# A change to a kernel

A Trainium2 kernel in Tile for eight cores. Each change is traced through the code before it is run; then its result is given, and at the end why.

## The inputs

From the reference program:

~~~python
kernel_name = 'mk_decoder_postln_d1_seqx_r4_f95a65'
~~~

The reference program's inputs, by name, type and shape, before any split over the cores:

~~~text
x: bfloat16 [4, 512, 256]
ctx_768: bfloat16 [4, 512, 192]
L0_attn_W_qkv: bfloat16 [3072, 256]
L0_attn_W_out: bfloat16 [256, 1024]
L0_attn_b_out: bfloat16 [256]
L0_xattn_w_q: bfloat16 [256, 1024]
L0_xattn_w_k: bfloat16 [192, 1024]
L0_xattn_w_v: bfloat16 [192, 1024]
L0_xattn_w_o: bfloat16 [1024, 256]
L0_xattn_b_o: bfloat16 [256]
L0_ffn_gate_w: bfloat16 [8, 256]
L0_ffn_gate_up_proj: bfloat16 [8, 256, 512]
L0_ffn_down_proj: bfloat16 [8, 256, 256]
~~~

## The kernel

This version passes the check below. Parts that the changes do not touch are left out, as marked.

~~~python
from concourse import mybir
import concourse.bass as bass
from concourse.masks import make_identity
A = mybir.AluOpType
AF = mybir.ActivationFunctionType
AX = mybir.AxisListType
f32, f16, bf = mybir.dt.float32, mybir.dt.float16, mybir.dt.bfloat16
i32 = mybir.dt.int32
# ... lines 9 to 15 stand in the diff
        "x": (("core_a", "core_b"), None, None),
        "ctx_768": (("core_a", "core_b"), None, None),
    }
class Buf:
    def __init__(self, ap):
        self.ap, self.writer, self.readers = ap, None, []
    def __getitem__(self, k):
        return self.ap[k]
class Plan:
    def __init__(self):
        self.ops = []
    def op(self, eng, cost, fn, r=(), w=(), lag=0.0, bias=0.0, alts=()):
        deps = set()
        for b in r:
            if b.writer is not None:
                deps.add(b.writer)
        for b in w:
            if b.writer is not None:
                deps.add(b.writer)
            deps.update(b.readers)
        i = len(self.ops)
        deps.discard(i)
        self.ops.append([[(eng, cost, fn)] + list(alts), deps, lag, bias])
        for b in w:
            b.writer, b.readers = i, []
        for b in r:
            b.readers.append(i)
        return i
    def issue(self):
# ... lines 45 to 52 left out
        for i in range(n - 1, -1, -1):
            alts, _, lag, bias = self.ops[i]
# ... lines 55 to 66 left out
        while len(order) < n:
# ... lines 68 to 74 left out
            t, _, e, _, _, _ = min(cand, key=lambda q: q[0])
# ... lines 76 to 87 left out
def kernel(tc, ins, outs):
# ... lines 89 to 92 left out
    V_, S_, P_, T_ = nc.vector, nc.scalar, nc.gpsimd, nc.tensor
    with tc.sbuf_pool(name="w", bufs=1) as wp, tc.psum_pool(name="ps", bufs=1) as pp:
# ... lines 95 to 97 left out
        def W(shape, name, dt=bf):
            return wp.tile(shape, dt, name=name)
        def B(shape, name, dt=bf):
            return Buf(W(shape, name, dt))
        def parts(t, n):
            return [Buf(t[:, k]) for k in range(n)]
        class Ring:
            def __init__(self, n, shape, name, dt, pool=None):
                self.b = [Buf((pool or wp).tile(shape, dt, name=f"{name}_{k}")) for k in range(n)]
                self.k = 0
            def get(self):
                self.k += 1
                return self.b[(self.k - 1) % len(self.b)]
        xq = B([128, 2, 256], "xq"); WoT = B([128, 8, 256], "WoT"); wq = B([128, 2, 1024], "wq"); wo = B([128, 8, 256], "wo")
        gwn = B([8, 256], "gwn"); gT = B([128, 2, 8], "gT"); bo1 = B([128, 256], "bo1"); bo2 = B([128, 256], "bo2")
        ident = W([128, 128], "ident"); ident16 = W([128, 128], "ident16", f16)
        make_identity(nc, ident16[:])
        make_identity(nc, ident[:])
        mz = W([128, 1], "mz", f32); nc.gpsimd.memset(mz[:], -Z0)
        eps = W([128, 1], "eps", f32); nc.gpsimd.memset(eps[:], 1e-5)
        mh = W([128, 1], "mh", f32); nc.gpsimd.memset(mh[:], -0.5)
        onesf = W([128, 128], "onesf", f32); nc.gpsimd.memset(onesf[:], 1.0)
        bones = W([128, 2], "bones")
        nc.gpsimd.memset(bones[:], 0.0)
        nc.gpsimd.memset(bones[0:64, 0:1], 1.0)
        nc.gpsimd.memset(bones[64:128, 1:2], 1.0)
        iota8 = W([128, 8, 8], "iota8", f32)
        for k in range(8):
            nc.gpsimd.memset(iota8[:, :, k:k + 1], float(k))
        sel = W([8, 8, 128], "sel", f16)
        nc.gpsimd.tensor_copy(sel[:], ident16[0:8, 0:8].rearrange("p (a o) -> p a o", o=1).broadcast_to([8, 8, 128]))
        KT = W([128, 8, 512], "KT", f32); QT = W([128, 8, 256], "QT", f32)
        V = W([128, 4, 16, 65], "V", f16); KT2 = W([128, 8, 512], "KT2", f16); V2 = W([128, 4, 16, 65], "V2", f16)
        nc.gpsimd.memset(V[:, :, :, 64:65], 1.0)
        nc.gpsimd.memset(V2[:, :, :, 64:65], 1.0)
# ... lines 133 to 167 stand in the diff
        rPT = Ring(2, [128, 8, 128], "pTs", f16, ptpool)
        early = early_cm.__enter__()
        def E(shape, name, dt=bf):
# ... lines 171 to 188 stand in the diff
        dma(.8, wk[:, 0, :], ins["L0_xattn_w_k"][0:128, :], wk)
        dma(.4, wk[64:128, 1, :], ins["L0_xattn_w_k"][128:192, :], wk1)
        dma(.8, wv[:, 0, :], ins["L0_xattn_w_v"][0:128, :], wv)
        dma(.4, wv[64:128, 1, :], ins["L0_xattn_w_v"][128:192, :], wv1)
        dma(.4, xq[:], x[0, bass.ds(half * 256, 256), :].rearrange("(k p) d -> p k d", p=128), xq)
        dma(.2, bo1[:], ins["L0_attn_b_out"].rearrange("(o d) -> o d", o=1).broadcast_to([128, 256]), bo1)
        dma(.2, bo2[:], ins["L0_xattn_b_o"].rearrange("(o d) -> o d", o=1).broadcast_to([128, 256]), bo2)
        dma(.1, gwn[:], ins["L0_ffn_gate_w"][:, :], gwn)
        dma(1.6, wq[:], ins["L0_xattn_w_q"].rearrange("(k p) e -> p k e", p=128), wq)
        dma(1.6, wo[:], ins["L0_xattn_w_o"].rearrange("(k p) d -> p k d", p=128), wo)
        early_users = [xT, xqT, wk, wv, wk1, wv1] + cTb + list(WTb.values())
        def mms(out, pairs):
            def go():
                for k, (l, r) in enumerate(pairs):
                    T_.matmul(out, lhsT=l, rhs=r, start=k == 0, stop=k == len(pairs) - 1)
            return go
        def copy_any(dst, src, eng, r, w, n=512):
# ... lines 206 to 248 stand in the diff
            op("V", .08, lambda: V_.tensor_tensor(ry[:], rj[:].bitcast(f32), rj[:].bitcast(f32), A.mult), r=[rj], w=[ry])
            op("V", .08, lambda: V_.tensor_tensor(ry[:], ry[:], vs[:], A.mult), r=[vs], w=[ry])
            op("V", .08, lambda: V_.tensor_scalar(ry[:], ry[:], -0.5, 1.5, A.mult, A.add), w=[ry])
            op("V", .08, lambda: V_.tensor_tensor(isg[:, :, hs], ry[:], rj[:].bitcast(f32), A.mult), r=[ry, rj], w=[isgb[hg]])
            op("V", .08, lambda: V_.scalar_tensor_tensor(nbias[:, :, hs], vs[:], -Z0 / 16, isg[:, :, hs], A.mult, A.mult), r=[vs, isgb[hg]], w=[nbb[hg]])
        def project_v():
            for tk in range(4):
                for hh in range(2):
                    ps = rTS.get()
                    op("T", .45, mms(ps[:], [(xT[:, k, tk * 128:(tk + 1) * 128], WT[:, k, 2048 + hh * 512:2560 + hh * 512]) for k in range(2)]), r=[xT, WTb["v"]], w=[ps])
                    op("A", .48, lambda ps=ps, tk=tk, hh=hh: S_.activation(V[:, tk, hh * 8:(hh + 1) * 8, 0:64], ps[:].rearrange("p (a b) -> p a b", a=8), AF.Relu), r=[ps], w=[Vb[tk][hh]], alts=[("V", .6, lambda ps=ps, tk=tk, hh=hh: V_.tensor_scalar(V[:, tk, hh * 8:(hh + 1) * 8, 0:64], ps[:].rearrange("p (a b) -> p a b", a=8), 0.0, None, A.max))])
        def context_kv():
            for blk in range(8):
                ps = rTS.get()
                op("T", .45, mms(ps[:], [(wk[:, 0, blk * 128:(blk + 1) * 128], cT[:, 0, :]), (wk[64:128, 1, blk * 128:(blk + 1) * 128], cT[64:128, 1, :])]), r=[wk, wk1] + cTb, w=[ps])
                copy_any(KT2[:, blk, :], ps[:], "A", [ps], [KT2b[blk]])
            for tk in range(4):
                for hh in range(2):
                    ps = rTS.get()
                    op("T", .45, mms(ps[:], [(cT[:, 0, tk * 128:(tk + 1) * 128], wv[:, 0, hh * 512:(hh + 1) * 512]), (cT[64:128, 1, tk * 128:(tk + 1) * 128], wv[64:128, 1, hh * 512:(hh + 1) * 512])]), r=[wv, wv1] + cTb, w=[ps])
                    copy_any(V2[:, tk, hh * 8:(hh + 1) * 8, 0:64], ps[:].rearrange("p (a b) -> p a b", a=8), "A", [ps], [V2b[tk][hh]])
            pg = rTS.get()
            pgb = pg.ap[:].bitcast(bf)
            def gt():
                for k in range(2):
                    T_.transpose(pgb[:, k * 8:(k + 1) * 8], gwn[:, k * 128:(k + 1) * 128], ident[0:8, 0:8])
            op("T", .1, gt, r=[gwn], w=[pg])
            op("V", .08, lambda: V_.tensor_copy(gT[:], pgb[:, 0:16].rearrange("p (a b) -> p a b", a=2)), r=[pg], w=[gT])
        def load_late():
            def go():
                early_cm.__exit__(None, None, None)
                late_box["cm"] = tc.sbuf_pool(name="late", bufs=1, reuse_waits="tile")
                late = late_box["cm"].__enter__()
                late_box["gup"] = late.tile([128, 8, 2, 512], bf, name="gup"); late_box["dwn"] = late.tile([128, 8, 2, 256], bf, name="dwn")
                nc.sync.dma_start(out=late_box["gup"][:], in_=ins["L0_ffn_gate_up_proj"].rearrange("e (k p) q -> p e k q", p=128))
                nc.sync.dma_start(out=late_box["dwn"][:], in_=ins["L0_ffn_down_proj"].rearrange("e (k p) q -> p e k q", p=128))
            op("D", 9.5, go, r=early_users, w=early_users + [moe_w], lag=1.7)
# ... lines 286 to 293 stand in the diff
                        hp = slice(o_ * 64, o_ * 64 + 64)
                        T_.matmul(ss[o_][:], lhsT=QT[hp, blk, isl], rhs=KT[hp, blk, :], start=True, stop=True)
# ... lines 296 to 302 stand in the diff
                       alts=[("A", .71, lambda T=T, S=S, sc=sc: S_.activation(T[:], S[:], AF.Identity, bias=mz[:], scale=sc)),
                             ("V", .4, lambda T=T, S=S, sc=sc: V_.tensor_scalar(T[:], S[:], sc, -Z0, A.mult, A.add))])
        thr_of = {}
        def search(it, hg):
            t = dp = g = None
            get = lambda n: sm[hg][n].get()
# ... lines 309 to 319 stand in the diff
                            extra = []
                        else:
                            extra.append(ex)
                    d = get("d"); t = get("t")
                    vop(lambda cs=cs, d=d: V_.tensor_scalar(d[:], cs[:], 0.5, 256 - 46.5, A.mult, A.add), [cs] + extra, d)
# ... lines 325 to 337 stand in the diff
                for hh in range(ND):
                    M = (rMb if last else rM)[hg].get()
                    T = T16[hg][hh]
                    if p == 0:
                        op("V", .202, lambda M=M, T=T: V_.tensor_scalar(M[:], T[:], 0.0, None, A.is_ge), r=[T], w=[M])
                    elif not last:
                        op("V", .263, lambda M=M, T=T, t=t, hh=hh: V_.tensor_scalar(M[:], T[:], t[:, hh:hh + 1], None, A.is_ge), r=[T, t], w=[M])
                    else:
                        op("V", .263, lambda M=M, T=T, t=t, hh=hh: V_.tensor_scalar(M[:], T[:], t[:, hh:hh + 1], -BIG, A.is_ge, A.mult), r=[T, t], w=[M])
                    idn = ident if last else ident16
                    op("T", .29, mms(cnt[:, hh, :], [(idn[:], M[:, k * 64:(k + 1) * 64]) for k in range(8)]), r=[M], w=[countb[hg][hh]])
                    if last:
                        Y = rY[hg].get()
# ... lines 351 to 358 stand in the diff
                vop(lambda c=c, d=d: V_.tensor_scalar(d[:], c[:], 46.5, None, A.subtract), [c], d)
                if p == 0:
                    t = get("t")
                    vop(lambda c=c, t=t: V_.tensor_scalar(t[:], c[:], 46.5, GAIN, A.subtract, A.mult), [c], t)
                else:
                    aw = get("aw"); dm = get("dm"); u = get("u"); pr = get("pr"); fl = get("fl"); gn = get("gn"); tn = get("t")
                    vop(lambda pr=pr, d=d, dp=dp: V_.tensor_tensor(pr[:], d[:], dp[:], A.mult), [d, dp], pr)
                    vop(lambda aw=aw, d=d: V_.tensor_tensor(aw[:], d[:], d[:], A.mult), [d], aw)
                    if p == 1:
                        vop(lambda fl=fl, pr=pr: V_.tensor_scalar(fl[:], pr[:], 0.0, -0.4 * GAIN, A.is_lt, A.mult), [pr], fl)
                        vop(lambda gn=gn, fl=fl: V_.tensor_scalar(gn[:], fl[:], GAIN, None, A.add), [fl], gn)
                    else:
                        vop(lambda fl=fl, pr=pr: V_.tensor_scalar(fl[:], pr[:], 0.0, -0.4, A.is_lt, A.mult), [pr], fl)
                        vop(lambda gn=gn, fl=fl, g=g: V_.scalar_tensor_tensor(gn[:], fl[:], 1.0, g[:], A.add, A.mult), [fl, g], gn)
                    vop(lambda dm=dm, aw=aw, d=d: V_.scalar_tensor_tensor(dm[:], aw[:], 16.0, d[:], A.is_gt, A.mult), [aw, d], dm)
                    vop(lambda u=u, dm=dm, gn=gn: V_.tensor_tensor(u[:], dm[:], gn[:], A.mult), [dm, gn], u)
                    vop(lambda tn=tn, t=t, u=u: V_.tensor_tensor(tn[:], t[:], u[:], A.add), [t, u], tn)
                    t = tn; g = gn
# ... lines 377 to 391 stand in the diff
                    p = rP.get()
                if hh % 2:
                    op("V", .663, lambda p=p, S=S, e=e, hh=hh: V_.scalar_tensor_tensor(p[:, hh % 2, :], S[:], th[:, hh:hh + 1], e[:], A.is_ge, A.mult), r=[S, th, e], w=[p])
                else:
                    mk = rMK.get()
                    op("V", .396, lambda mk=mk, S=S, hh=hh: V_.tensor_scalar(mk[:], S[:], th[:, hh:hh + 1], None, A.is_ge), r=[S, th], w=[mk])
                    op("P", 1.11, lambda p=p, mk=mk, e=e, hh=hh: P_.tensor_tensor(p[:, hh % 2, :], mk[:], e[:], A.mult), r=[mk, e], w=[p])
                if hh % 2 == 0:
# ... lines 400 to 431 stand in the diff
                tb[name] = Ring(n, shape, "t_" + name, dt)
            return tb[name].get()
        def transpose_cols(src, srcb, n, eng="A"):
            pt = rTS.get()
            ptv = pt.ap[:].bitcast(f16)
            def go():
                for k in range(n):
                    T_.transpose(ptv[:, k * 128:(k + 1) * 128], src[:, k * 128:(k + 1) * 128], ident16[:])
            op("T", .065 * n, go, r=srcb, w=[pt])
            dst = tl([128, n, 128], f"tc{n}", f16, 1 if n == 8 else 3)
            dv, sv = dst[:], ptv[:, 0:n * 128].rearrange("p (a b) -> p a b", a=n)
            op("A", .05 + n * .1075, lambda: S_.copy(dv, sv), r=[pt], w=[dst], alts=[("V", .07 + n * .066, lambda: V_.tensor_copy(dv, sv))])
            return dst
        def layernorm(r, o, o16=None):
            st = tl([128, 6], "st"); mv = tl([128, 2], "mv"); rs = tl([128, 1], "rs")
            op("V", .33, lambda: V_.bn_stats(st[:], r[:]), r=[r], w=[st])
            op("V", .08, lambda: V_.bn_aggr(mv[:], st[:]), r=[st], w=[mv])
            op("P", .15, lambda: P_.tensor_tensor(rs[:], mv[:, 1:2], eps[:], A.add), r=[mv], w=[rs])
            op("P", .5, lambda: P_.tensor_tensor(rs[:], rs[:], mh[:], A.pow), w=[rs])
            for d in ([o16] if o16 else []) + [o]:
                op("V", .33, lambda d=d: V_.tensor_scalar(d[:], r[:], mv[:, 0:1], rs[:], A.subtract, A.mult), r=[r, mv, rs], w=[d])
        def proj(w_, w, resid, name):
            po = rTO.get()
            ot = OTt[w_]
            op("T", 8 * .115, mms(po[:, 0:256], [(ot[:, k, :], w[:, k, :]) for k in range(8)]), r=OTb[w_] + [w], w=[po])
            r = tl([128, 256], name)
            op("V", .34, lambda: V_.tensor_tensor(r[:], po[:, 0:256], resid[:], A.add), r=[po, resid], w=[r])
            return r
        def tail(it):
            xb = tl([128, 256], "xb")
            op("P", .63, lambda: P_.tensor_tensor(xb[:], xq[:, it, :], bo1[:], A.add), r=[xq, bo1], w=[xb])
            r1 = proj(0, WoT, xb, "r1")
            x1 = tl([128, 256], "x1")
            x1b = tl([128, 256], "x1b", f16)
            layernorm(r1, x1, x1b)
            xr = tl([128, 256], "xr")
            op("P", .63, lambda: P_.tensor_tensor(xr[:], x1[:], bo2[:], A.add), r=[x1, bo2], w=[xr])
            x1T = transpose_cols(x1b.ap, [x1b], 2)
            Q2 = tl([128, 8, 128], "Q2", f16); q2b = tl_parts.setdefault("Q2", [Buf(None), Buf(None)])
            for b4 in range(2):
                ps = rTS.get()
                def q2mm(ps=ps, b4=b4):
                    for b in range(4):
                        blk = b4 * 4 + b
# ... lines 476 to 482 stand in the diff
                def s2(s=s, h=h, hp=hp):
                    for j in range(4):
                        T_.matmul(s[:, j * 128:(j + 1) * 128], lhsT=KT2[hp, h // 2, j * 128:(j + 1) * 128], rhs=Q2[hp, h // 2, :], start=True, stop=True)
# ... lines 486 to 497 stand in the diff
            layernorm(r2, x2, x2b)
            x2l = tl([128, 256], "x2l", f16)
            op("V", .33, lambda: V_.tensor_tensor(x2l[:], x2[:], x2b[:], A.subtract), r=[x2, x2b], w=[x2l])
            x2T = transpose_cols(x2b.ap, [x2b], 2)
            x2lT = transpose_cols(x2l.ap, [x2l], 2)
            pr_ = rTO.get()
            op("T", .15, mms(pr_[:, 0:8], [(a_[:, k, :], gT[:, k, :]) for a_ in (x2T, x2lT) for k in range(2)]), r=[x2T, x2lT, gT], w=[pr_])
            t8 = tl([128, 8], "t8"); nm = tl([128, 1], "nm"); pe = tl([128, 8], "pe"); z = tl([128, 1], "z")
            rt = tl([128, 8], "rt"); den = tl([128, 1], "den"); rt16 = tl([128, 8], "rt16", f16)
            def vop(fn, r, w):
                op("V", .077, fn, r=r, w=[w])
            vop(lambda: V_.max(t8[:], pr_[:, 0:8]), [pr_], t8)
            vop(lambda: V_.tensor_scalar(nm[:], t8[:, 0:1], -1.0, None, A.mult), [t8], nm)
            op("A", .3, lambda: S_.activation(pe[:], pr_[:, 0:8], AF.Exp, bias=nm[:], accum_out=z[:]), r=[pr_, nm], w=[pe, z])
            vop(lambda: V_.scalar_tensor_tensor(rt[:], pr_[:, 0:8], t8[:, 1:2], pe[:], A.is_ge, A.mult), [pr_, t8, pe], rt)
            vop(lambda: V_.tensor_reduce(den[:], rt[:], AX.X, A.add), [rt], den)
            vop(lambda: V_.scalar_tensor_tensor(z[:], z[:], 1e-9, den[:], A.mult, A.add), [den], z)
            vop(lambda: V_.scalar_tensor_tensor(den[:], z[:], 1e-9, den[:], A.mult, A.add), [z], den)
            vop(lambda: V_.reciprocal(den[:], den[:]), [], den)
            vop(lambda: V_.tensor_scalar(rt16[:], rt[:], den[:], 0.5, A.mult, A.mult), [rt, den], rt16)
# ... lines 518 to 520 left out
            op("V", .15, lambda: V_.tensor_copy(rT[:], ptr.ap[:].bitcast(f16)[0:8, 0:128]), r=[ptr], w=[rT])
            R = tl([128, 8, 128], "R", f16); rb = tl_parts.setdefault("R", [Buf(None), Buf(None)])
# ... lines 523 to 530 left out
            for e_ in range(8):
                xs = tl([128, 2, 128], "xs", f16, 3)
                op("P", .63, lambda xs=xs, e_=e_: P_.tensor_tensor(xs[:], x2T[:], R[:, e_:e_ + 1, :].broadcast_to([128, 2, 128]), A.mult), r=[x2T, rb[e_ // 4]], w=[xs],
                   alts=[("V", .2, lambda xs=xs, e_=e_: V_.tensor_tensor(xs[:], x2T[:], R[:, e_:e_ + 1, :].broadcast_to([128, 2, 128]), A.mult))])
                ps = rTS.get()
                def gu(ps=ps, e_=e_, b0=0, rhs=x2T):
                    gup = late_box["gup"]
                    for b in range(b0, b0 + 2):
                        mms(ps[:, b * 128:(b + 1) * 128], [(gup[:, e_, k, b * 128:(b + 1) * 128], rhs[:, k, :]) for k in range(2)])()
                gb = Buf(None); ub = Buf(None)
                op("T", .26, gu, r=[x2T, moe_w], w=[ps, gb])
                op("T", .26, lambda gu=gu, xs=xs: gu(b0=2, rhs=xs), r=[xs, moe_w, gb], w=[ub])
                th = tl([128, 256], "th", f32, 2)
                op("A", .265, lambda th=th, ps=ps: S_.activation(th[:], ps[:, 0:256], AF.Tanh, scale=0.5), r=[ps, gb], w=[th])
                hg = tl([128, 256], "hg", f16, 2)
                op("V", .335, lambda hg=hg, th=th, ps=ps: V_.scalar_tensor_tensor(hg[:], th[:], 1.0, ps[:, 0:256], A.add, A.mult), r=[th, ps], w=[hg])
                hh = tl([128, 2, 128], "hh", f16, 2)
                op("V", .335, lambda hg=hg, hh=hh, ps=ps: V_.tensor_tensor(hh[:], hg[:].rearrange("p (a b) -> p a b", a=2), ps[:, 256:512].rearrange("p (a b) -> p a b", a=2), A.mult), r=[hg, ps, ub], w=[hh])
                def dn(hh=hh, e_=e_):
                    for k in range(2):
                        T_.matmul(pd[:, 0:256], lhsT=hh[:, k, :], rhs=late_box["dwn"][:, e_, k, :], start=e_ == 0 and k == 0, stop=e_ == 7 and k == 1)
                op("T", .24, dn, r=[hh, moe_w], w=[pd])
            acc = tl([128, 256], "acc")
            op("V", .34, lambda: V_.tensor_tensor(acc[:], pd[:, 0:256], x2[:], A.add), r=[pd, x2], w=[acc])
# ... lines 555 to 580 stand in the diff
            psn = [0]
            banks = [b_.ap for r_ in (rS, rTS, rO, rTO) for b_ in r_.b]
            def bank():
                psn[0] += 1
                return banks[psn[0] % 4]
            def ps_s(dt=f32, n=512):
                return bank()[:, 0:n]
            def ps_t(dt=bf, n=1024):
                return bank()[:].bitcast(dt)
            def ps_o(n=512):
                psn[0] += 1
                return banks[4 + psn[0] % 2][:, 0:n]
            def evict(dst, src):
                nc.scalar.copy(dst, src)
            class sb:
                wide_ = [b_.ap for g_ in S32 for b_ in g_]
                half_ = [b_.ap for g_ in T16 for b_ in g_]
# ... lines 598 to 609 left out
                def tile(cls, shape, dt, name, tag=None, bufs=1):
                    n = 1
                    for q_ in shape[1:]:
                        n *= q_
                    if name not in cls.held:
                        cls.held[name] = [0, [cls.place(n, dt) for _ in range(2 if name == "tc2" else 1)]]
                    h_ = cls.held[name]
                    h_[0] += 1
                    v_ = h_[1][h_[0] % len(h_[1])]
                    return v_ if len(shape) == 2 else v_.rearrange("p (a b) -> p a b", a=shape[1])
            def transpose_cols(src, n):
                pt = ps_t(f16)
# ... lines 622 to 635 left out
            def norm_heads(O, po, h0):
                rc = sb.tile([128, 4, 1], f32, name="rc")
                nc.vector.reciprocal(rc[:], po[:, :, 64:65])
                nc.vector.tensor_tensor(O[:, h0 * 64:(h0 + 4) * 64].rearrange("p (a b) -> p a b", a=4), po[:, :, 0:64], rc[:].broadcast_to([128, 4, 64]), A.mult)
            def proj(O, w, resid):
                OT = transpose_cols(O, 8)
                po = ps_o(256)
# ... lines 643 to 647 left out
            for it in range(2):
# ... lines 649 to 651 left out
                O = sb.tile([128, 1024], f16, name="O")
                for h in range(16):
# ... lines 654 to 657 left out
                    sg = sb.tile([128, 512], f32, name="sg")
                    nc.scalar.copy(sf[:], s[:])
                    m8 = sb.tile([128, 7, 8], f32, name="m8")
# ... lines 661 to 672 left out
                    pT = transpose_cols(p, 4)
                    if h % 4 == 0:
                        po = ps_o(260).rearrange("p (a b) -> p a b", a=4)
# ... lines 676 to 687 left out
                for b4 in range(2):
                    ps = ps_s()
                    for b in range(4):
                        blk = b4 * 4 + b
# ... lines 692 to 694 left out
                O2 = sb.tile([128, 1024], f16, name="O2")
                for h in range(16):
# ... lines 697 to 704 left out
                    pT = transpose_cols(e, 4)
                    if h % 4 == 0:
                        po = ps_o(260).rearrange("p (a b) -> p a b", a=4)
# ... lines 708 to 749 left out
                    hg = sb.tile([128, 256], f32, name="hg")
                    nc.vector.scalar_tensor_tensor(hg[:], th[:], 1.0, ps[:, 0:256], A.add, A.mult)
                    hh = sb.tile([128, 2, 128], f16, name="hh")
# ... lines 753 to 762 left out
        for c0, lo, hi in ((0, -0.5, 7.5), (32, 2.0 ** -15, 0.125), (64, 1e-30, 1e30)):
            op("V", .1, lambda c0=c0, lo=lo: V_.tensor_scalar(ok[:, c0:c0 + 32], chk[:, c0:c0 + 32], lo, None, A.is_ge), r=chk_users, w=[okb])
            op("V", .1, lambda c0=c0, hi=hi: V_.scalar_tensor_tensor(ok[:, c0:c0 + 32], chk[:, c0:c0 + 32], hi, ok[:, c0:c0 + 32], A.is_le, A.mult), r=chk_users, w=[okb])
        pf = rO.get()
        op("T", .2, lambda: T_.matmul(pf[0:1, 0:96], lhsT=onesf[:, 0:1], rhs=ok[:], start=True, stop=True), r=[okb], w=[pf])
        op("V", .2, lambda: V_.tensor_reduce(fsum[:], pf[0:1, 0:96], AX.X, A.add), r=[pf], w=[fsum])
        op("V", .1, lambda: V_.tensor_scalar(flag[:, 0:1], fsum[:], 128 * 96 - 0.5, None, A.is_lt), r=[fsum], w=[flag])
# ... lines 770 to 776 left out
        with tc.sbuf_pool(name="ev", bufs=1) as evp:
            every = evp.tile([128, 2, 8, 256], bf, name="every")
            with tc.collective(replica_groups=[list(range(8))], shared_outs=[every[:]], sems=1) as cc:
                (recv,) = cc.sems
                for it in range(2):
                    cc.remote_dma_broadcast_einops(every[:, it], yt[it][:], remote_sem=recv, repeat="R p f -> S p R f")
# ... lines 783 to 785 left out
~~~

## The check

Each version is built for the chip and then run in the instruction-level simulator with its race detector on. The run must end, and the outputs must be finite and agree with the reference within bounds. A version can fail by a data race, a semaphore race, a deadlock, NaN or inf, wrong values, a read of memory that it has not written, or a refusal by the build. The simulator fills memory that was never written with NaN and refuses most reads of bytes that still belong to an earlier tile. Tile gives a tile its slot at its first write; tiles of one tag take their slots in the order in which the code first writes them, while other ready work may be reordered; a deadlock over slots is found when the kernel is built. The race detector takes semaphore waits and drains, with what follows from them, as order. Queue order serves between TensorE's matmuls and transposes, except in the row-tile case below; on another engine it does not order a compute instruction's write after an earlier compute instruction's read, whatever the distance. It also counts as data races, when nothing orders them, two engines on one PSUM bank and 32-partition quadrant, reads included; two matmuls from different row tiles of one tiling mode into one bank and quadrant; and two Pool instructions in which different Q7 cores both read or both write the same 16 partitions, the cores being counted from each operand's start partition. A wait on an engine's compute instruction covers its earlier compute instructions. Most reads of SBUF or PSUM bytes last written under another tensor's name are refused, padding included.

## Change 1, to the kernel above

~~~diff
--- before.py
+++ after.py
@@ -9,7 +9,8 @@
 Z0 = 1.3316
 GAIN = 1.0 / 88
 NPASS = 7
-ACT_HEADS = 2
+GROUPS = ((0, 6), (6, 6), (12, 4))
+ACT_HEADS = (2, 2, 1)
 BIG = 2.0 ** 100
 def input_shard_spec():
     return {
@@ -133,35 +134,35 @@
         KTb = parts(KT, 8); QTb = parts(QT, 8); KT2b = parts(KT2, 8)
         Vb = [[Buf(None) for _ in range(2)] for _ in range(4)]; V2b = [[Buf(None) for _ in range(2)] for _ in range(4)]
         krhs = W([128, 8, 2], "krhs", f32); nc.gpsimd.memset(krhs[:], 0.0)
-        rS = Ring(2, [128, 512], "pS", f32, pp)
-        counts = [pp.tile([128, 8, 64], f32, name=f"cnt{k}") for k in range(2)]
+        rS = Ring(3, [128, 512], "pS", f32, pp)
+        counts = [pp.tile([128, 8, 64], f32, name=f"cnt{k}") for k in range(3)]
         countb = [parts(c, 8) for c in counts]
-        rTS = Ring(2, [128, 512], "pT", f32, pp)
+        rTS = rS
         rO = Ring(1, [128, 512], "pO", f32, pp)
         rTO = Ring(1, [128, 512], "pTO", f32, pp)
-        S32 = [[B([128, 512], f"S32_{g}_{k}", f32) for k in range(8)] for g in range(2)]
-        T16 = [[B([128, 512], f"T16_{g}_{k}", f16) for k in range(8)] for g in range(2)]
-        rM = [Ring(3, [128, 512], f"M{g}", f16) for g in range(2)]
-        rMb = [Ring(2, [128, 512], f"Mb{g}", bf) for g in range(2)]
-        rY = [Ring(1, [128, 512], f"Y{g}", f32) for g in range(2)]
-        rE = [Ring(2, [128, 512], f"e{g}", f16) for g in range(2)]
+        NG = len(GROUPS)
+        S32 = [[B([128, 512], f"S32_{g}_{k}", f32) for k in range(GROUPS[g][1])] for g in range(NG)]
+        T16 = [[B([128, 512], f"T16_{g}_{k}", f16) for k in range(GROUPS[g][1])] for g in range(NG)]
+        rM = [Ring(2, [128, 512], f"M{g}", f16) for g in range(NG)]
+        rMb = [Ring(2, [128, 512], f"Mb{g}", bf) for g in range(NG)]
+        rY = [Ring(1, [128, 512], f"Y{g}", f32) for g in range(NG)]
+        rE = [Ring(2, [128, 512], f"e{g}", f16) for g in range(NG)]
         rMK = Ring(2, [128, 512], "mk", f16)
         rJ = Ring(1, [128, 512], "junk", f16)
         rP = Ring(2, [128, 2, 512], "p", f16)
-        Ob = [[Buf(None) for _ in range(4)] for _ in range(2)]
-        Ot = [W([128, 1024], f"O_{k}", f16) for k in range(2)]
+        rOb = [Ring(2, [128, 128], f"O{k}", f16) for k in range(2)]
         rE2 = Ring(3, [128, 4, 128], "e2", bf)
-        sm = [{n: Ring(3, [128, 8], f"{n}{g}", f32) for n in ("c", "d", "t", "aw", "dm", "u", "pr", "fl", "gn", "nt", "sg")} for g in range(2)]
-        m8 = [W([128, 8, 8], f"m8_{g}", f32) for g in range(2)]; m8b = [parts(m, 8) for m in m8]
-        oh = [B([128, 8, 8], f"oh_{g}", f32) for g in range(2)]
-        thr = [Ring(2, [128, 8], f"thr{g}", f32) for g in range(2)]
+        sm = [{n: Ring(3, [128, GROUPS[g][1]], f"{n}{g}", f32) for n in ("c", "d", "t", "aw", "dm", "u", "pr", "fl", "gn", "nt", "sg")} for g in range(NG)]
+        m8 = [W([128, GROUPS[g][1], 8], f"m8_{g}", f32) for g in range(NG)]; m8b = [parts(m8[g], GROUPS[g][1]) for g in range(NG)]
+        oh = [B([128, GROUPS[g][1], 8], f"oh_{g}", f32) for g in range(NG)]
+        thr = [Ring(2, [128, GROUPS[g][1]], f"thr{g}", f32) for g in range(NG)]
         chk = W([128, 96], "chk", f32)
-        qi = [[Buf(chk[:, (it * 2 + g) * 8:(it * 2 + g) * 8 + 8]) for g in range(2)] for it in range(2)]
+        qi = [[Buf(chk[:, it * 16 + h0:it * 16 + h0 + n]) for h0, n in GROUPS] for it in range(2)]
         rcs = [[Buf(chk[:, 32 + w_ * 32 + it * 16:48 + w_ * 32 + it * 16]) for it in range(2)] for w_ in range(2)]
         chk_users = [b_ for l_ in qi for b_ in l_]
-        k2s = [B([128, 8], f"k2s{g}", f32) for g in range(2)]
-        isg = W([128, 2, 16], "isg", f32); isgb = [Buf(None), Buf(None)]
-        nbias = W([128, 2, 16], "nbias", f32); nbb = [Buf(None), Buf(None)]
+        k2s = [B([128, GROUPS[g][1]], f"k2s{g}", f32) for g in range(NG)]
+        isg = W([128, 2, 16], "isg", f32); isgb = [Buf(None) for _ in GROUPS]
+        nbias = W([128, 2, 16], "nbias", f32); nbb = [Buf(None) for _ in GROUPS]
         yt = [B([128, 256], f"y{it}") for it in range(2)]
         ptp = tc.sbuf_pool(name="ptp", bufs=1)
         ptpool = ptp.__enter__()
@@ -171,18 +172,18 @@
             return Buf(early.tile(shape, dt, name=name))
         xT = E([128, 2, 512], "xT"); xqT = E([128, 2, 256], "xqT"); cT = E([128, 2, 512], "cT"); cTb = [Buf(None), Buf(None)]
         WT = early.tile([128, 2, 3072], bf, name="WT")
-        WTb = {n: Buf(None) for n in ("k0", "q0", "k1", "q1", "v")}
+        WTb = {n: Buf(None) for n in ("k0", "q0", "k1", "q1", "k2", "q2", "v")}
         wk = E([128, 2, 1024], "wk"); wv = E([128, 2, 1024], "wv"); wk1 = Buf(None); wv1 = Buf(None)
         Wqkv = ins["L0_attn_W_qkv"]
         def dma(cost, out, in_, w, tr=False):
             f = nc.sync.dma_start_transpose if tr else nc.sync.dma_start
             op("D", cost, lambda: f(out=out, in_=in_), w=[w], lag=1.7, bias=1000.0)
         def wt(n, a, b):
-            dma(1.2 if b - a == 512 else 2.1, WT[:, :, a:b], Wqkv[a:b, :], WTb[n], True)
+            dma(.3 + (b - a) * .00175, WT[:, :, a:b], Wqkv[a:b, :], WTb[n], True)
         dma(1.2, xT[:], x[0, :, :], xT, True)
-        wt("k0", 1024, 1536)
+        wt("k0", 1024, 1408)
         dma(1.1, xqT[:], x[0, bass.ds(half * 256, 256), :], xqT, True)
-        wt("q0", 0, 512); wt("k1", 1536, 2048); wt("q1", 512, 1024); wt("v", 2048, 3072)
+        wt("q0", 0, 384); wt("k1", 1408, 1792); wt("q1", 384, 768); wt("k2", 1792, 2048); wt("q2", 768, 1024); wt("v", 2048, 3072)
         for k in range(2):
             dma(1.1, cT[:, k, :], ctx[0, :, k * 64:k * 64 + 128], cTb[k], True)
         dma(1.9, WoT[:], ins["L0_attn_W_out"][:, :], WoT, True)
@@ -206,43 +207,46 @@
             op("A", .05 + n * .84e-3, lambda: S_.copy(dst, src), r=r, w=w, alts=[("V", .07 + n * 1.04e-3, lambda: V_.tensor_copy(dst, src))])
         def project_qk(hg):
             kn, qn = WTb[f"k{hg}"], WTb[f"q{hg}"]
-            bs = slice(hg * 4, hg * 4 + 4)
+            h0, nh = GROUPS[hg]
+            b0, nb = h0 // 2, nh // 2
+            bs = slice(b0, b0 + nb)
             q2 = S32[hg][0]; kk = S32[hg][1]
             q2v = q2.ap[:].bitcast(bf).rearrange("p (a b) -> p a b", a=4)
-            kkv = kk.ap[:, 0:256].rearrange("p (a b) -> p a b", a=4)
-            for b in range(4):
-                blk = hg * 4 + b
+            kkv = kk.ap[:, 0:nb * 64].rearrange("p (a b) -> p a b", a=nb)
+            for b in range(nb):
+                blk = b0 + b
                 ps = rS.get()
                 op("T", .45, mms(ps[:], [(WT[:, k, 1024 + blk * 128:1152 + blk * 128], xT[:, k, :]) for k in range(2)]), r=[kn, xT], w=[ps])
-                copy_any(KT[:, blk, :], ps[:], "AV"[b % 2], [ps], [KTb[blk]])
-            op("A", .3, lambda: S_.activation(kkv, KT[:, bs, 0:64], AF.Square), r=KTb[hg * 4:hg * 4 + 4], w=[kk])
-            for b2 in range(2):
+                copy_any(KT[:, blk, :], ps[:], "A", [ps], [KTb[blk]])
+            op("A", .3, lambda: S_.activation(kkv, KT[:, bs, 0:64], AF.Square), r=KTb[bs], w=[kk])
+            for b2 in range(0, nb, 2):
                 ps = rTS.get()
-                def qmm(ps=ps, b2=b2):
-                    for h in range(2):
-                        blk = hg * 4 + b2 * 2 + h
+                m = min(2, nb - b2)
+                def qmm(ps=ps, b2=b2, m=m):
+                    for h in range(m):
+                        blk = b0 + b2 + h
                         mms(ps[:, h * 256:(h + 1) * 256], [(WT[:, k, blk * 128:(blk + 1) * 128], xqT[:, k, :]) for k in range(2)])()
-                op("T", .45, qmm, r=[qn, xqT], w=[ps])
-                pv = ps[:].rearrange("p (a b) -> p a b", a=2)
-                b0 = hg * 4 + b2 * 2
-                op("A", .48, lambda pv=pv, b2=b2: S_.activation(q2v[:, b2 * 2:b2 * 2 + 2, :], pv, AF.Square), r=[ps], w=[q2])
-                copy_any(QT[:, b0:b0 + 2, :], pv, "V", [ps], QTb[b0:b0 + 2])
+                op("T", .23 * m, qmm, r=[qn, xqT], w=[ps])
+                pv = ps[:, 0:m * 256].rearrange("p (a b) -> p a b", a=m)
+                op("A", .05 + m * .22, lambda pv=pv, b2=b2, m=m: S_.activation(q2v[:, b2:b2 + m, :], pv, AF.Square), r=[ps], w=[q2])
+                copy_any(QT[:, b0 + b2:b0 + b2 + m, :], pv, "V", [ps], QTb[b0 + b2:b0 + b2 + m], 256 * m)
             kr = Buf(None)
-            op("V", .33, lambda: V_.tensor_reduce(krhs[0:64, bs, 0], kkv[0:64], AX.X, A.add), r=[kk], w=[kr])
-            op("V", .33, lambda: V_.tensor_reduce(krhs[64:128, bs, 1], kkv[64:128], AX.X, A.add), r=[kk], w=[kr])
+            op("V", .1 + .065 * nb, lambda: V_.tensor_reduce(krhs[0:64, bs, 0], kkv[0:64], AX.X, A.add), r=[kk], w=[kr])
+            op("V", .1 + .065 * nb, lambda: V_.tensor_reduce(krhs[64:128, bs, 1], kkv[64:128], AX.X, A.add), r=[kk], w=[kr])
             pk = rTO.get()
             def stat():
-                T_.matmul(pk[:, 0:8], lhsT=onesf[:], rhs=krhs[:, bs, :].rearrange("p a b -> p (a b)"), start=True, stop=True)
+                T_.matmul(pk[:, 0:nh], lhsT=onesf[:], rhs=krhs[:, bs, :].rearrange("p a b -> p (a b)"), start=True, stop=True)
                 for it in range(2):
-                    for b in range(4):
-                        T_.matmul(pk[:, 8 + it * 8 + b * 2:10 + it * 8 + b * 2], lhsT=q2v[:, b, it * 128:(it + 1) * 128], rhs=bones[:], start=True, stop=True)
+                    for b in range(nb):
+                        c_ = 8 + it * 8 + b * 2
+                        T_.matmul(pk[:, c_:c_ + 2], lhsT=q2v[:, b, it * 128:(it + 1) * 128], rhs=bones[:], start=True, stop=True)
             op("T", .7, stat, r=[kr, q2], w=[pk])
             ks = k2s[hg]
-            vs = B([128, 2, 8], f"vs{hg}", f32); ri = B([128, 2, 8], f"ri{hg}", i32); rj = B([128, 2, 8], f"rj{hg}", i32); ry = B([128, 2, 8], f"ry{hg}", f32)
-            hs = slice(hg * 8, hg * 8 + 8)
-            op("V", .08, lambda: V_.tensor_scalar(ks[:], pk[:, 0:8], 1.0 / 4096, 1e-20, A.mult, A.add), r=[pk], w=[ks])
+            vs = B([128, 2, nh], f"vs{hg}", f32); ri = B([128, 2, nh], f"ri{hg}", i32); rj = B([128, 2, nh], f"rj{hg}", i32); ry = B([128, 2, nh], f"ry{hg}", f32)
+            hs = slice(h0, h0 + nh)
+            op("V", .08, lambda: V_.tensor_scalar(ks[:], pk[:, 0:nh], 1.0 / 4096, 1e-20, A.mult, A.add), r=[pk], w=[ks])
             for it in range(2):
-                op("V", .08, lambda it=it: V_.tensor_tensor(vs[:, it, :], pk[:, 8 + it * 8:16 + it * 8], ks[:], A.mult), r=[pk, ks], w=[vs])
+                op("V", .08, lambda it=it: V_.tensor_tensor(vs[:, it, :], pk[:, 8 + it * 8:8 + it * 8 + nh], ks[:], A.mult), r=[pk, ks], w=[vs])
             op("V", .08, lambda: V_.tensor_scalar(vs[:], vs[:], 1e-20, None, A.add), w=[vs])
             op("V", .08, lambda: V_.tensor_scalar(ri[:], vs[:].bitcast(i32), 1, None, A.logical_shift_right), r=[vs], w=[ri])
             op("V", .08, lambda: V_.tensor_scalar(rj[:], ri[:], -1.0, 1597463007.0, A.mult, A.add), r=[ri], w=[rj])
@@ -286,8 +290,8 @@
         moe_w = Buf(None)
         def prep(it, hg):
             isl = slice(it * 128, (it + 1) * 128)
-            for h2 in range(4):
-                blk = hg * 4 + h2
+            for h2 in range(GROUPS[hg][1] // 2):
+                blk = GROUPS[hg][0] // 2 + h2
                 ss = [rS.get(), rS.get()]
                 def smm(ss=ss, blk=blk):
                     for o_ in range(2):
@@ -296,7 +300,7 @@
                 op("T", 1.07, smm, r=[QTb[blk], KTb[blk]], w=ss)
                 for o_ in range(2):
                     hh = h2 * 2 + o_
-                    h = hg * 8 + hh
+                    h = GROUPS[hg][0] + hh
                     copy_any(S32[hg][hh][:], ss[o_][:], "A", [ss[o_]], [S32[hg][hh]])
                     T, S, sc = T16[hg][hh], S32[hg][hh], isg[:, it, h:h + 1]
                     op("P", .66, lambda T=T, S=S, sc=sc: P_.tensor_scalar(T[:], S[:], sc, -Z0, A.mult, A.add), r=[S, isgb[hg]], w=[T],
@@ -309,11 +313,12 @@
             def vop(fn, r, w):
                 op("V", .077, fn, r=r, w=[w])
             cnt = counts[hg]
+            NH = GROUPS[hg][1]
             for p in range(NPASS):
                 last = p == NPASS - 1
                 if p == 0 and it == 1:
                     cs = get("c")
-                    for hh in range(8):
+                    for hh in range(NH):
                         j = rJ.get(); T = T16[hg][hh]
                         op("A", .71, lambda j=j, T=T, hh=hh, cs=cs: S_.activation(j[:], T[:], AF.Sign, accum_out=cs[:, hh:hh + 1]), r=[T], w=[j, cs] if hh == 0 else [j, (ex := Buf(None))])
                         if hh == 0:
@@ -325,13 +330,13 @@
                     vop(lambda t=t, d=d: V_.tensor_scalar(t[:], d[:], GAIN, None, A.mult), [d], t)
                     dp = d
                     continue
-                ND = 8 - ACT_HEADS if 0 < p and not last else 8
+                ND = NH - ACT_HEADS[hg] if 0 < p and not last else NH
                 c = get("c")
                 cx = []
-                if ND < 8:
+                if ND < NH:
                     nt = get("nt"); sg_ = get("sg")
                     vop(lambda nt=nt, t=t: V_.tensor_scalar(nt[:], t[:], -1.0, None, A.mult), [t], nt)
-                    for hh in range(ND, 8):
+                    for hh in range(ND, NH):
                         j = rJ.get(); T = T16[hg][hh]; ex = Buf(None)
                         op("A", .8, lambda j=j, T=T, hh=hh, nt=nt, sg_=sg_: S_.activation(j[:], T[:], AF.Sign, bias=nt[:, hh:hh + 1], accum_out=sg_[:, hh:hh + 1]), r=[T, nt], w=[j, sg_ if hh == ND else ex])
                         cx.append(sg_ if hh == ND else ex)
@@ -351,8 +356,8 @@
                         op("P", 1.11, lambda Y=Y, M=M, hh=hh: P_.tensor_tensor(Y[:], S32[hg][hh][:], M[:], A.add), r=[S32[hg][hh], M], w=[Y])
                         op("V", .602, lambda Y=Y, hh=hh: V_.max(m8[hg][:, hh, :], Y[:]), r=[Y], w=[m8b[hg][hh]])
                 op("V", .075 * ND, lambda c=c, ND=ND: V_.tensor_reduce(c[:, 0:ND], cnt[:, 0:ND, :], AX.X, A.add), r=countb[hg][0:ND], w=[c])
-                if ND < 8:
-                    vop(lambda c=c, sg_=sg_, ND=ND: V_.tensor_scalar(c[:, ND:8], sg_[:, ND:8], 0.5, 256.0, A.mult, A.add), cx, c)
+                if ND < NH:
+                    vop(lambda c=c, sg_=sg_, ND=ND: V_.tensor_scalar(c[:, ND:NH], sg_[:, ND:NH], 0.5, 256.0, A.mult, A.add), cx, c)
                 if last:
                     break
                 d = get("d")
@@ -377,15 +382,14 @@
                 dp = d
             q = qi[it][hg]; o8 = oh[hg]; th = thr[hg].get()
             vop(lambda: V_.tensor_scalar(q[:], c[:], 1.0 / BIG, 50.0, A.mult, A.add), [c], q)
-            op("V", .13, lambda: V_.tensor_tensor(o8[:], iota8[:], q[:].rearrange("p (a o) -> p a o", o=1).broadcast_to([128, 8, 8]), A.is_equal), r=[q], w=[o8])
+            op("V", .13, lambda: V_.tensor_tensor(o8[:], iota8[:, 0:NH, :], q[:].rearrange("p (a o) -> p a o", o=1).broadcast_to([128, NH, 8]), A.is_equal), r=[q], w=[o8])
             op("V", .13, lambda: V_.tensor_tensor(o8[:], o8[:], m8[hg][:], A.mult), r=m8b[hg], w=[o8])
             op("V", .13, lambda: V_.tensor_reduce(th[:], o8[:], AX.X, A.add), r=[o8], w=[th])
             thr_of[it, hg] = th
         def attend(it, hg):
             th = thr_of[it, hg]
-            po = None
-            for hh in range(8):
-                h = hg * 8 + hh
+            for hh in range(GROUPS[hg][1]):
+                h = GROUPS[hg][0] + hh
                 e = rE[hg].get(); S = S32[hg][hh]
                 op("A", .613, lambda e=e, S=S, h=h: S_.activation(e[:], S[:], AF.Exp, bias=nbias[:, it, h:h + 1], scale=1.0 / 16), r=[S, nbb[hg]], w=[e])
                 if hh % 2 == 0:
@@ -400,32 +404,29 @@
                     continue
                 pT = rPT.get()
                 op("D", 1.2, lambda p=p, pT=pT: nc.sync.dma_start_transpose(out=pT[:], in_=p[:].rearrange("p a b -> p (a b)")), r=[p], w=[pT], lag=1.7)
-                for h in (h - 1, h):
-                    if h % 4 == 0:
-                        po = rO.get()
-                    pov = po.ap[:, 0:260].rearrange("p (a b) -> p a b", a=4)
-                    op("T", .16, mms(pov[:, h % 4, :], [(pT[:, (h % 2) * 4 + j, :], V[:, j, h, :]) for j in range(4)]), r=[pT] + [Vb[j][hg] for j in range(4)], w=[po])
-                    if h % 4 == 3:
-                        norm_heads(it, 0, Ot[it], pov, po, h - 3, Ob[it][h // 4])
-        def norm_heads(it, w_, O, pov, po, h0, ob):
+                po = rO.get()
+                pov = po.ap[:, 0:130].rearrange("p (a b) -> p a b", a=2)
+                def av(pov=pov, pT=pT, h=h):
+                    for k in range(2):
+                        mms(pov[:, k, :], [(pT[:, k * 4 + j, :], V[:, j, h - 1 + k, :]) for j in range(4)])()
+                op("T", .32, av, r=[pT] + [Vb[j][h // 8] for j in range(4)], w=[po])
+                norm_heads(it, 0, pov, po, h - 1)
+        def norm_heads(it, w_, pov, po, h0):
             c0 = 32 + w_ * 32 + it * 16 + h0
             rc = Buf(None)
             chk_users.append(rc)
-            rcv = chk[:, c0:c0 + 4].rearrange("p (a o) -> p a o", o=1)
-            op("V", .09, lambda: V_.reciprocal(rcv, pov[:, :, 64:65]), r=[po], w=[rc])
-            op("V", .34, lambda: V_.tensor_tensor(O[:, h0 * 64:(h0 + 4) * 64].rearrange("p (a b) -> p a b", a=4), pov[:, :, 0:64], rcv.broadcast_to([128, 4, 64]), A.mult), r=[po, rc], w=[ob])
+            rcv = chk[:, c0:c0 + 2].rearrange("p (a o) -> p a o", o=1)
+            ob = rOb[w_].get()
+            op("V", .08, lambda: V_.reciprocal(rcv, pov[:, :, 64:65]), r=[po], w=[rc])
+            op("V", .21, lambda: V_.tensor_tensor(ob[:].rearrange("p (a b) -> p a b", a=2), pov[:, :, 0:64], rcv.broadcast_to([128, 2, 64]), A.mult), r=[po, rc], w=[ob])
             ot, otb = OTt[w_], OTb[w_]
-            k0 = h0 // 2
             pt = rTS.get()
-            ptv = pt.ap[:].bitcast(f16)
-            def go():
-                for k in range(2):
-                    T_.transpose(ptv[:, k * 128:(k + 1) * 128], O[:, (k0 + k) * 128:(k0 + k + 1) * 128], ident16[:])
-            op("T", .13, go, r=[ob], w=[pt])
-            dv, sv = ot[:, k0:k0 + 2, :], ptv[:, 0:256].rearrange("p (a b) -> p a b", a=2)
-            op("A", .265, lambda: S_.copy(dv, sv), r=[pt], w=[otb[h0 // 4]], alts=[("V", .2, lambda: V_.tensor_copy(dv, sv))])
+            ptv = pt.ap[:].bitcast(f16)[:, 0:128]
+            op("T", .07, lambda: T_.transpose(ptv, ob[:], ident16[:]), r=[ob], w=[pt])
+            dv = ot[:, h0 // 2, :]
+            op("A", .16, lambda: S_.copy(dv, ptv), r=[pt], w=[otb[h0 // 2]], alts=[("V", .14, lambda: V_.tensor_copy(dv, ptv))])
         OTt = [W([128, 8, 128], f"OT{k}", f16) for k in range(2)]
-        OTb = [[Buf(None) for _ in range(4)] for _ in range(2)]
+        OTb = [[Buf(None) for _ in range(8)] for _ in range(2)]
         tb = {}
         def tl(shape, name, dt=f32, n=1):
             if name not in tb:
@@ -476,7 +477,6 @@
                         mms(ps[:, b * 128:(b + 1) * 128], [(wq[:, k, blk * 128:(blk + 1) * 128], x1T[:, k, :]) for k in range(2)])()
                 op("T", .5, q2mm, r=[wq, x1T], w=[ps])
                 copy_any(Q2[:, b4 * 4:b4 * 4 + 4, :], ps[:].rearrange("p (a b) -> p a b", a=4), "AV"[b4], [ps], [q2b[b4]])
-            O2 = tl([128, 1024], "O2", f16); o2b = tl_parts.setdefault("O2", [Buf(None) for _ in range(4)])
             for h in range(16):
                 hp = slice((h % 2) * 64, (h % 2) * 64 + 64)
                 s = rTS.get()
@@ -486,12 +486,12 @@
                 op("T", .24, s2, r=[KT2b[h // 2], q2b[h // 8]], w=[s])
                 e = rE2.get()
                 op("A", .478, lambda e=e, s=s: S_.activation(e[:], s[:].rearrange("p (a b) -> p a b", a=4), AF.Exp, scale=1.0 / 8), r=[s], w=[e])
-                if h % 4 == 0:
+                if h % 2 == 0:
                     po = rTO.get()
-                pov = po.ap[:, 0:260].rearrange("p (a b) -> p a b", a=4)
-                op("T", .16, mms(pov[:, h % 4, :], [(e[:, j, :], V2[:, j, h, :]) for j in range(4)]), r=[e] + [V2b[j][h // 8] for j in range(4)], w=[po])
-                if h % 4 == 3:
-                    norm_heads(it, 1, O2, pov, po, h - 3, o2b[h // 4])
+                pov = po.ap[:, 0:130].rearrange("p (a b) -> p a b", a=2)
+                op("T", .16, mms(pov[:, h % 2, :], [(e[:, j, :], V2[:, j, h, :]) for j in range(4)]), r=[e] + [V2b[j][h // 8] for j in range(4)], w=[po])
+                if h % 2:
+                    norm_heads(it, 1, pov, po, h - 1)
             r2 = proj(1, wo, xr, "r2")
             x2 = tl([128, 256], "x2")
             x2b = tl([128, 256], "x2b", f16)
@@ -555,26 +555,34 @@
             layernorm(acc, yt[it])
         tl_parts = {}
         wide = Ring(0, None, None, None)
-        wide.b = rTS.b + rS.b
-        project_qk(0)
-        prep(0, 0)
-        project_qk(1)
-        prep(0, 1)
+        wideo = Ring(0, None, None, None)
+        def widen():
+            extra = []
+            for g in range(NG):
+                b_ = Buf(counts[g][:].rearrange("p a b -> p (a b)"))
+                b_.readers = sorted({i_ for c_ in countb[g] for i_ in c_.readers + [c_.writer] if i_ is not None})
+                extra.append(b_)
+            wide.b = rS.b + extra[0:2]
+            wideo.b = rTO.b + extra[2:3]
+        for g in range(NG):
+            project_qk(g)
+            prep(0, g)
         project_v()
-        search(0, 0)
-        search(0, 1)
-        attend(0, 0)
-        prep(1, 0)
-        attend(0, 1)
-        prep(1, 1)
+        for g in range(NG):
+            search(0, g)
+        for g in range(NG):
+            attend(0, g)
+            prep(1, g)
         context_kv()
         load_late()
         tail(0)
-        search(1, 0)
-        search(1, 1)
-        attend(1, 0)
-        attend(1, 1)
+        for g in range(NG):
+            search(1, g)
+        for g in range(NG):
+            attend(1, g)
+        widen()
         rTS = wide
+        rTO = wideo
         tail(1)
         def exact():
             gup, dwn = late_box["gup"], late_box["dwn"]
~~~

### Trace

1. Hunks in order.
 - Constants: `GROUPS = ((0, 6), (6, 6), (12, 4))`, `ACT_HEADS` per group.
 - Allocation: `rS` goes 2 to 3 banks, `counts` 2 to 3, and `rTS = rS`. The rings `rM`, `rMb`, `rY`, `rE`, `sm`, `thr` exist per three groups. `Ot` becomes `rOb`; `qi`, `isgb`, `nbb` are regrouped.
 - Loads: `WT`'s q and k columns are loaded in 384/384/256-column pieces.
 - `project_qk`: block counts 3, 3, 2, with statistics columns to match.
 - `prep`, `search`: head counts from `GROUPS`.
 - `attend`, `norm_heads`: pairs of heads, `po` 130 columns wide, `OTb` of 8. `tail` drops `O2`.
 - Schedule: loops over groups, then `widen()`, and then `rTS` and `rTO` are rebound.

2. PSUM count. `rS` 3, `counts` 3 (8*64*4 = 2048 bytes, one bank each), `rO` 1, `rTO` 1. That is 8 banks of 8, and `rTS` adds none.

3. Does `prep` with three banks put two row tiles in one bank? Pairs go (0,1), (2,0), (1,2). Each `smm` writes partitions 0-63 operands to one bank and 64-127 operands to the other. Reuse of bank 0 for the other row tile comes after the `copy_any` that reads it, and `w=ss` carries that dependence. The ACT read stands between them under Tile's same-bank tracking.

4. `project_qk`. Group 0: b0=0, nb=3. The K loop runs blk 0, 1, 2. The Q loop gives b2=0 with m=2 and b2=2 with m=1. `q2v` is 4*256 bf16 = 2048 bytes, exactly one S32 tile, and 3 slices are used. Group 1: blk 3..5, columns 384:768, matching `wt("q1", 384, 768)`; K columns 1408:1792 match. Group 2: blk 6, 7, columns 768:1024 and 1792:2048. `stat` writes pk 0:nh, 8:8+nh and 16:16+nh. The reads `pk[:, 8 + it * 8:8 + it * 8 + nh]` stay inside the written columns.

5. `search`. For hg=0, ND is 6 at p=0, 4 at p 1..5 and 6 at the last. ACT fills `sg_[:, 4:6]`, and `c[:, ND:NH]` takes 4:6. For hg=2, NH=4 and ND=3, so column 3 comes from ACT. `iota8[:, 0:NH, :]` matches `oh`. `chk` columns for `qi` are 0:6, 6:12, 12:16 and 16:22, 22:28, 28:32, so all 32 `qi` columns are written.

6. `attend`. Heads h-1 and h sit in one half of 8, so `Vb[j][h // 8]` covers both. The first pair of group 1 is (6,7), half 0; its last pair is (10,11), half 1. `pT[:, k * 4 + j, :]` matches the p layout. `ob` is 128 f16 columns, transposed to `ot[:, h0 // 2, :]`, k = 0..7. `proj` reads all eight `OTb` entries. Could `ob` be overwritten before its transpose? The ring Buf has the transpose as a reader, so that closes.

7. `widen`. Each extra Buf gets as readers all readers and writers of its eight `countb` entries, after all three `search(1, *)` calls. An operation that writes it therefore follows them in the plan. The AP from `rearrange` accepts `[:]` and `bitcast`. `rTO` becomes two banks, used only in `tail(1)`.

8. `exact`. `banks` now starts S0, S1, S2, S0, and 4, 5 are S1, S2, so `ps_o` aliases `bank()`. Before, the list was S0, S1, T0, T1, S0, S1, with an aliasing too. Whether the flag opens this path is decided by `chk`; in-range data leaves the flag at 0. The guard lines are left out. It is no failure for ordinary inputs as far as the print shows.

9. SBUF space per partition, in bytes, each tile padded to 32. Change first: rMb +2048, rY +2048, rE +2048, Ot to rOb -3072, O2 -2048. That leaves +1024. `sm`: 33 tiles of 32, 32 and 32 (24, 24 and 16 padded) against 33*64, +1056. thr +64, k2s +32, vs/ri/rj/ry +128. Total growth 2304.

10. Is there room? Constants and weights: xq 1024, WoT, wq, wo 12288, gwn 512, gT 32, bo1, bo2 1024, identities 512, mz/eps/mh 96, onesf 512, bones 32, iota8 256, sel 2048, KT 16384, QT 8192, V 8320, KT2 8192, V2 8320, krhs 64: 67808. S32 32768 and T16 16384: 116960. rM, rMb, rY, rE 4*6144: 141536. rMK 2048, rJ 1024, rP 4096, rOb 1024, rE2 3072: 152800. sm 3168, m8 and oh 1024, thr 192, chk 384, k2s 96, isg and nbias 256, yt 1024, vs group 640, OT 4096: 163680.

11. `tl` tiles: tc2 1536, st/mv/rs 96, xb, r1, x1, xr, r2, x2, acc 7168, x1b, x2b, x2l 1536, Q2 2048, seven router tiles 224, R 2048, xs 1536, th 2048, hg 1024, hh 1024. That is 20288, giving 183968. `ptp` has 4096: 188064. `early` has xT 2048, xqT 1024, cT 2048, WT 12288, wk and wv 8192 = 25600: 213664. `w`, `ptp` and `early` are open together. The late pool, 24576, takes the place of `early`.

12. The limit: the Trainium skill's SBUF page gives 224 KiB active less a 16 KiB descriptor scratch, about 208 KiB. The sum exceeds it by about 800, before `rT`, `ok`, `fsum` and `flag`, whose allocations are left out (about 256 + 384 + 64). With them it is 214368. The earlier kernel by the same count is 212064, under the limit by about 750. The counts agree with a version that built, and growth of 2304 does not fit in that.

13. What could undo that? Without the 32-byte padding, the total falls by roughly 1.6 KB to near 212.7 KB, which would just fit. Padding is how the allocator is described, so the sum with it stands, with thin margin.

14. Weighing. Order, PSUM sharing, indices and values close in steps 3 to 7; the `exact` aliasing is dormant. The one finding is space, met at build on every schedule. The forecast is that the allocator will find no room for the three groups' rings beside `early`. The remaining doubt is the small margin.

Verdict before the run: the build refuses it (chance of passing: 46 in 100).

### Result

The version deadlocked.

~~~text
concourse.bass_interp.DeadlockException: Deadlock detected!
Tile e2_0_222 (needed by I-2301, InstActivation from kernel.py::488) is waiting for a slot of tag 'e2_0' (without tag= or offset=, a tile's tag is its name) of pool 'w' (bufs=1); all of that tag's slots are held by e2_0_211.
If the tiles on a line above must be live at the same time, raise bufs= for their tag or give some of them another tag.
Core 0, ins I-2307, InstActivation from kernel.py::341 deadlocked waiting for instruction I-2301, InstActivation from kernel.py::488 to start in instruction I-2307
Core 0, ins I-2333, InstMatmult from kernel.py::204 deadlocked waiting for instruction I-2301, InstActivation from kernel.py::488 to complete in instruction I-2333
Core 0, ins I-2334, InstMatmult from kernel.py::204 deadlocked waiting for instruction I-2301, InstActivation from kernel.py::488 to complete in instruction I-2334
Core 0, ins I-2334, InstMatmult from kernel.py::204 deadlocked waiting for instruction I-2333, InstMatmult from kernel.py::204 to start in instruction I-2334
Core 0, ins I-2335, InstMatmult from kernel.py::204 deadlocked waiting for instruction I-2334, InstMatmult from kernel.py::204 to start in instruction I-2335
Core 0, ins I-2338, InstActivation from kernel.py::488 deadlocked waiting for instruction I-2307, InstActivation from kernel.py::341 to start in instruction I-2338
Core 0, ins I-2339, InstMatmult from kernel.py::485 deadlocked waiting for instruction I-230
~~~

## Trying a fix

The message's two tiles come from different rings. `rE = [Ring(2, [128, 512], f"e{g}", f16) ...]` reaches g = 2 with the change and names its tiles `e2_0` and `e2_1`; `rE2 = Ring(3, [128, 4, 128], "e2", bf)` makes the same names. One name is one tag with one slot. Eleven tiles lie between 211 and 222, as the allocations between them count. `e2_0_211` is first written by `attend(0, 2)` and needed again by `attend(1, 2)`; line 488, the exp in `tail(0)`, wants the slot before that. Line 341, a Sign activation of `search`, queues behind it. A repair can give distinct names. Two more distinct tiles would raise step 12's true demand by 2048 bytes, so one ring of three, `e`, serves all groups. No other printed ring names clash.

~~~diff
--- before.py
+++ after.py
@@ -147,5 +147,5 @@
         rMb = [Ring(2, [128, 512], f"Mb{g}", bf) for g in range(NG)]
         rY = [Ring(1, [128, 512], f"Y{g}", f32) for g in range(NG)]
-        rE = [Ring(2, [128, 512], f"e{g}", f16) for g in range(NG)]
+        rE = [Ring(3, [128, 512], "e", f16)] * NG
         rMK = Ring(2, [128, 512], "mk", f16)
         rJ = Ring(1, [128, 512], "junk", f16)
~~~

Every tile in these rings now has its own tag, and Plan orders each reuse after its readers. The six tiles counted for `rE` become three, so step 12's 214368 bytes fall to 211296, below the 212064 counted for the kernel that built. Sharing adds only edges from earlier planned uses to later ones. The risks are the left-out allocations and any race that the deadlock hid, chiefly on the shared `rS` banks. Chance of passing: 77 in 100.

The patched version produced NaN or inf.

~~~text
concourse.bass_interp.WorkerFailure: Worker process crashed during simulation: 8 (exit code 1)
Worker 8 raised bass_rust.NonfiniteError: pS_0_152 has 61 nonfinite elements, 0.046539306640625%
~~~

### A second try, on top of the first

The slot deadlock is gone and the simulator now runs; another fault shows. 61 is 0.046539 percent of 131072, so `pS_0` was seen as [128, 1024] two-byte elements. The printed code that fills such a view is `proj` in `exact`, with `transpose_cols(O, 8)`. With `rTS = rS` widened, `banks` starts S0, S1, S2, S0, S1, S2: step 8 noted this and took the path for dormant. `ps_o` takes S1 or S2 and `po` stays open over four heads, in which three heads call `bank()` likely six times and overwrite it. `norm_heads` then takes reciprocals of foreign words, and `O` likely holds the inf. The earlier list shared two banks also, S0 and S1. A repair must give eight distinct banks. What raised the flag is not printed.

~~~diff
--- before.py
+++ after.py
@@ -588,5 +588,5 @@
             gup, dwn = late_box["gup"], late_box["dwn"]
             psn = [0]
-            banks = [b_.ap for r_ in (rS, rTS, rO, rTO) for b_ in r_.b]
+            banks = [b_.ap for b_ in rTS.b[0:4] + rO.b + rTO.b + rTS.b[4:5]]
             def bank():
                 psn[0] += 1
~~~

At `exact`, `rTS` holds three `pS` banks and two count banks, `rTO` holds `pTO` and the third count bank. The new list names all eight once: the four that `bank()` rotates over and the two of `ps_o` no longer meet, so `po` survives its four heads. The risks are that the exact path is an inference from the view size, that left-out lines may use the list otherwise, and that a fault in the fast path may be what raises the flag. Chance of passing: 50 in 100.

The patched version passed the check.

The pass confirms both patches together; nothing was run on a chip. They cure the name clash and, on the evidence of that run, the bank sharing; that `exact` ran was a guess from the view size and left-out lines. If it ran, the flag was up, and neither patch touches what raised it, so the pass does not show that the fast path of the change gives right values. Given up: three `rE` tiles and separate exp buffers per group. "Eleven tiles lie between" is false: ten do. "must give eight distinct banks" is false: `bank()` and `ps_o` index six.

## Why change 1 failed

`Ring` names its tiles `f"{name}_{k}"`, and the message of the deadlock states the rule: without `tag=` or `offset=` a tile's tag is its name. The kernel before the change had groups 0 and 1 only, so `"e2"` was unique.

The second fault has its own rule: a bank that holds an open result may not be handed out as scratch before that result has been read. `bank()` indexes `banks` 0 to 3 and `ps_o` indexes 4 and 5, so with `po` open over four heads, entries 4 and 5 may not be among the first four. Before the change they were among them too: `exact` reads `rTS` after `rTS = wide`, and the list began S0, S1, T0, T1, S0, S1. That version passed, and the runs do not show whether it took this path. With the new list as the only edit between the two runs, NaN or inf became a pass, which bears out the sharing as the cause. The build stop under change 1 is the deadlock's alone.

On a chip. The build stops while the instructions are being ordered, so no program exists and nothing reaches a chip.

The trace in hindsight. No step compared names. Step 1 listed `rE` among the rings that exist per three groups, and step 10 charged `rE` and `rE2` separately. Expanding `f"e{g}"` at g = 2 beside the printed `"e2"` would have shown the shared tags.

The same omission falsifies step 12. The byte recount holds for distinct tags, 214368, but `e2_0` and `e2_1` are shared, 1024 bytes each. The estimate becomes 212320, under about 212,800; net growth is 256, within the margin of about 750. The growth of 2304 in step 9, the sums of steps 10 and 11 and the conclusion of step 13 carry the same overcount, and step 14's forecast falls with them.

Step 8 saw that `ps_o` aliases `bank()` and that an aliasing existed before, then set it aside because in-range data leaves the flag at 0. Once the build went through, the run ended in NaN or inf, and it passed when only the bank list was changed. So "dormant" in step 14 was not safe. The step could have followed one `po` over its four heads and found it overwritten, whatever the flag does.

To carry over. When a change raises the count in a loop that builds tile names, expand every generated name and compare it with all other names in that pool. A collision shares a slot, which can deadlock persistent buffers and also lowers the space sum. When it changes the rings behind a bank list, write the list out by index, and do not excuse an alias because its path looks dormant.
